# A change to a kernel

A Trainium2 kernel in raw Bass. Each change is traced through the code before it is run; then its result is given, and at the end why.

## The inputs

The reference program's inputs, by name, type and shape:

~~~text
x: float32 [10000, 128]
adj: float32 [10000, 10000]
L0_gnn_item_feat: float32 [10000, 128]
L0_gnn_W_item: float32 [128, 128]
L0_gnn_b_item: float32 [128]
L0_gnn_W_user: float32 [128, 128]
L0_gnn_b_user: float32 [128]
L0_ffn_Wg: float32 [128, 8]
L0_ffn_bg: float32 [8]
L0_ffn_bias: float32 [8]
L0_ffn_W1: float32 [8, 128, 256]
L0_ffn_b1: float32 [8, 256]
L0_ffn_W2: float32 [8, 256, 128]
L0_ffn_b2: float32 [8, 128]
~~~

## The kernel

This version passes the check below.

~~~python
from contextlib import ExitStack
import concourse.bass as bass
from concourse import mybir
F32 = mybir.dt.float32
F32R = mybir.dt.float32r
U32 = mybir.dt.uint32
ALU = mybir.AluOpType
ACT = mybir.ActivationFunctionType
P = 128
N = 10000
D = 128
E = 8
H = 256
HC = E * H // P
PER = P // E
BLOCK = 512
FULL = N // BLOCK
LAST = N - FULL * BLOCK
BLOCKS = FULL + 1
Q = 4
assert LAST > 0 and BLOCK == Q * P and LAST % (2 * Q) == 0
TILES = -(-N // P)
CHUNKS = [2] * 39 + [1]
CH = len(CHUNKS)
FIRST = [sum(CHUNKS[:c]) for c in range(CH + 1)]
RING, LO_RING = 5, 4
AHEAD_HI, AHEAD_LO = 4, 3
assert sum(CHUNKS) == TILES and CH % RING == 0 and CH % LO_RING == 0
GROUPS = -(-TILES // 4)
HR = 4
SR = 3
ITEMS = HR - 1
H_AHEAD = 3
H_MADE = [4 * (g - H_AHEAD) + 2 for g in range(GROUPS)]
QUARTER = HC * P // 4
EPS = 1e-5
TAIL = N - (TILES - 1) * P
QUAD = 32
assert 0 < TAIL <= QUAD and P == 4 * QUAD
CR = 4 * E
TURN_X1, TURN_LN, GATE, TURN_C, TURN_X, USER = 5, 13, 20, 30, 60, 70
LAYER1 = [31 + 4 * k for k in range(HC)]
LATE = [50 + round(3.67 * k) for k in range(HC)]
TO_SPLIT, TO_LAYER2 = 6, 16
W_LOAD = (0, 2, 4, 6, 8, 10, 16, 18)
W_SPLIT = (5, 7, 9, 11, 13, 15, 21, 22)
LOAD_X, LOAD_XT = 13, 33
assert LAYER1[-1] - TILES < TURN_LN and LATE[-1] - TILES < TURN_C < LAYER1[0]
assert max(LAYER1[-1], LATE[-1]) + TO_LAYER2 < TILES + LAYER1[0] + TO_LAYER2
C_ID, C_WU, C_WG, C_B1, C_BU, C_IOTA, C_END = 0, 128, 256, 264, 280, 281, 313
S_WI, S_B2, S_B2_LOW, S_SIGN, S_BG, S_BIAS, S_END = 0, 128, 256, 384, 385, 417, 449
def chunk_of(slot):
    return next(c for c in range(CH) if slot < FIRST[c + 1])
def width(b):
    return LAST if isinstance(b, int) and b == BLOCKS - 1 else BLOCK
def layer1_slots(b, age):
    late = isinstance(b, int) and b - age == FULL - 1
    return [s - (age - 1) * TILES for s in (LATE if late else LAYER1)]
def result_chunk(b):
    return chunk_of(layer1_slots(b, 2)[-1] + TO_LAYER2)
def build(nc, adjT, adjT_last, itemT, x, x_last, xT, xT_last, w1, w2, consts, item_bias, selector, start,
          outT, outT_last):
    with ExitStack() as ctx:
        def sb(name, shape, dt=F32):
            return ctx.enter_context(nc.sbuf_tensor(name, shape, dt))
        def ps(name):
            return ctx.enter_context(nc.psum_tensor(name, [P, BLOCK], F32))
        def sem(name):
            return ctx.enter_context(nc.semaphore(name))
        raw = sb("raw", [P, RING, max(CHUNKS) * BLOCK])
        adj_hi = sb("adj_hi", [P, RING, max(CHUNKS) * BLOCK], F32R)
        adj_lo = sb("adj_lo", [P, LO_RING, max(CHUNKS) * BLOCK], F32R)
        h_hi = sb("h_hi", [P, TILES, D], F32R)
        h_lo = sb("h_lo", [P, TILES, D], F32R)
        w1_hi = sb("w1_hi", [P, HC * P], F32R)
        w1_lo = sb("w1_lo", [P, HC * P], F32R)
        w2_hi = sb("w2_hi", [P, HC * P], F32R)
        w2_lo = sb("w2_lo", [P, HC * P], F32R)
        cst = sb("cst", [P, C_END])
        gate_bias = sb("gate_bias", [P, Q, E])
        select = sb("select", [CR, P], F32R)
        b2_both = sb("b2_both", [CR, D], F32R)
        rows = sb("rows", [P, Q, D])
        cols = sb("cols", [P, BLOCK])
        xT_sb = sb("xT_sb", [P, BLOCK])
        x1T = sb("x1T", [P, BLOCK])
        x1T_old = sb("x1T_old", [P, BLOCK])
        out_sb = sb("out_sb", [P, BLOCK])
        wu_hi = sb("wu_hi", [P, D], F32R)
        wu_lo = sb("wu_lo", [P, D], F32R)
        xln_hi = sb("xln_hi", [P, BLOCK], F32R)
        xln_lo = sb("xln_lo", [P, BLOCK], F32R)
        ln_hi = sb("ln_hi", [P, BLOCK], F32R)
        ln_lo = sb("ln_lo", [P, BLOCK], F32R)
        pre = sb("pre", [P, 2, BLOCK])
        hid_sb = sb("hid_sb", [P, HR, BLOCK])
        hid_hi = sb("hid_hi", [P, SR, BLOCK], F32R)
        hid_lo = sb("hid_lo", [P, SR, BLOCK], F32R)
        stats = sb("stats", [P, 2, Q, 6])
        moments = sb("moments", [P, 2, Q, 2])
        var_eps = sb("var_eps", [P, 2, Q])
        rstd = sb("rstd", [P, 2, Q])
        shift = sb("shift", [P, 2, Q])
        spacer = sb("spacer", [1, 1])
        minus_half = sb("minus_half", [P, Q])
        logits = sb("logits", [P, Q, E])
        top = sb("top", [P, Q, 8])
        top_at = sb("top_at", [P, Q, 8], U32)
        top_f = sb("top_f", [P, Q, 2])
        gap = sb("gap", [P, Q])
        egap = sb("egap", [P, Q])
        den = sb("den", [P, Q])
        wt = sb("wt", [P, 2, Q])
        hot = sb("hot", [P, 2, Q, E])
        comb = sb("comb", [P, Q, E])
        comb_hi = sb("comb_hi", [P, Q, E], F32R)
        comb_two = sb("comb_two", [P, Q, 2, 2 * E])
        combT = sb("combT", [CR, BLOCK], F32R)
        ident = cst[:, C_ID:C_ID + P]
        wuT = cst[:, C_WU:C_WU + D]
        wg = cst[:, C_WG:C_WG + E]
        b1 = cst[:, C_B1:C_B1 + HC]
        b_user = cst[:, C_BU:C_BU + 1]
        iota = cst[:, C_IOTA:C_IOTA + Q * E].rearrange("p (q e) -> p q e", q=Q)
        wiT = x1T[:, S_WI:S_WI + D]
        b2_raw = x1T[0:CR, S_B2:S_B2 + D]
        b2_low = x1T[0:CR, S_B2_LOW:S_B2_LOW + D]
        b2_sign = x1T[0:CR, S_SIGN:S_SIGN + 1]
        bg = x1T[:, S_BG:S_BG + Q * E].rearrange("p (q e) -> p q e", q=Q)
        bias = x1T[:, S_BIAS:S_BIAS + Q * E].rearrange("p (q e) -> p q e", q=Q)
        item_bc = hid_sb[:, ITEMS, :]
        w_raw = [hid_sb[:, i, :] for i in range(4)] + [out_sb[:, :], xT_sb[:, :]] * 2
        select_raw = x1T_old[0:CR, 0:P]
        acc = ps("acc")
        y = ps("y")
        hid = [ps(f"hid{i}") for i in range(2)]
        wgt = ps("wgt")
        turn_a = ps("turn_a")
        turn_b = ps("turn_b")
        start_loaded = sem("start_loaded")
        bias_loaded = sem("bias_loaded")
        const_loaded = sem("const_loaded")
        select_loaded = sem("select_loaded")
        item_loaded = [sem(f"item_loaded{i}") for i in range(ITEMS)]
        w_loaded = [sem(f"w_loaded{i}") for i in range(8)]
        select_made = sem("select_made")
        small_made = sem("small_made")
        half_made = sem("half_made")
        h_made = sem("h_made")
        h_full = sem("h_full")
        h_hi_made = sem("h_hi_made")
        h_lo_made = sem("h_lo_made")
        h_last_made = sem("h_last_made")
        w_hi_made = sem("w_hi_made")
        w_lo_made = sem("w_lo_made")
        raw_loaded = [sem(f"raw_loaded{i}") for i in range(RING)]
        hi_ready = sem("hi_ready")
        lo_ready = sem("lo_ready")
        chunk_used = sem("chunk_used")
        acc_read = sem("acc_read")
        x_loaded = sem("x_loaded")
        xT_loaded = sem("xT_loaded")
        x_stats = sem("x_stats")
        x_rstd = sem("x_rstd")
        x_shift = sem("x_shift")
        x_normed = sem("x_normed")
        x_turned = sem("x_turned")
        xln_hi_made = sem("xln_hi_made")
        xln_lo_made = sem("xln_lo_made")
        x1_ready = sem("x1_ready")
        x1_turned = sem("x1_turned")
        x1_stats = sem("x1_stats")
        x1_rstd = sem("x1_rstd")
        x1_shift = sem("x1_shift")
        x1_normed = sem("x1_normed")
        ln_turned = sem("ln_turned")
        ln_hi_made = sem("ln_hi_made")
        ln_cols = sem("ln_cols")
        ln_lo_made = sem("ln_lo_made")
        gate_done = sem("gate_done")
        router = sem("router")
        gap_ready = sem("gap_ready")
        egap_ready = sem("egap_ready")
        comb_ready = sem("comb_ready")
        comb_turned = sem("comb_turned")
        combT_ready = sem("combT_ready")
        wgt_done = sem("wgt_done")
        hid_done = sem("hid_done")
        pre_ready = sem("pre_ready")
        hid_ready = sem("hid_ready")
        hid_hi_made = sem("hid_hi_made")
        hid_lo_made = sem("hid_lo_made")
        hid_used = sem("hid_used")
        out_ready = sem("out_ready")
        old_ready = sem("old_ready")
        out_stored = sem("out_stored")
        ROUTER_STEPS = 11
        SMALL = 5
        def upto(b, age, per, i):
            return b * per + (i + 1 - age * per)
        def ln_parts(b, age):
            if isinstance(b, int) and b - age == BLOCKS - 1:
                return adj_hi[:, 0, 0:BLOCK], adj_lo[:, 0, 0:BLOCK]
            return ln_hi[:, :], ln_lo[:, :]
        def sum_bank(b, age):
            return acc if isinstance(b, int) and b - age == BLOCKS - 1 else y
        def before(b, age, k, ring):
            if k >= ring:
                return upto(b, age, HC, k - ring)
            if isinstance(b, int) and b == age:
                return None
            return upto(b, age, HC, max(j for j in range(HC) if j % ring == k) - HC)
        def quarter(i):
            return slice(i % 4 * QUARTER, (i % 4 + 1) * QUARTER)
        block = ctx.enter_context(nc.Block())
        @block.sync
        def _(sp):
            def of(full, last, b):
                if isinstance(b, int) and b == BLOCKS - 1:
                    return last
                return full[bass.ds(b, 1)].rearrange("a p n -> (a p) n")
            def load_items(g):
                if g >= ITEMS:
                    sp.wait_ge(h_made, g - ITEMS + 1)
                n = min(4, TILES - 4 * g) * P
                sp.dma_start(hid_sb[:, g % ITEMS, 0:n], itemT[:, 4 * g * P:4 * g * P + n])\
                  .then_inc(item_loaded[g % ITEMS], 16)
            def load_adj(b, c):
                w = width(b)
                sp.dma_start(raw[:, c % RING, 0:CHUNKS[c] * w],
                             of(adjT, adjT_last, b)[:, FIRST[c] * w:FIRST[c + 1] * w])\
                  .then_inc(raw_loaded[c % RING], 16)
            def load_x(b):
                w = width(b)
                if not (isinstance(b, int) and b == 0):
                    sp.wait_ge(ln_turned, b)
                sp.dma_start(rows[0:w // Q, :, :].rearrange("p q d -> p (q d)"), of(x, x_last, b))\
                  .then_inc(x_loaded, 16)
            def load_xT(b):
                w = width(b)
                if not (isinstance(b, int) and b == 0):
                    sp.wait_ge(x1_ready, b)
                if isinstance(b, int) and b == 1:
                    sp.wait_ge(w_lo_made, 8)
                sp.dma_start(xT_sb[:, 0:w], of(xT, xT_last, b)).then_inc(xT_loaded, 16)
            def store(b, age):
                w = width(b - age)
                sp.wait_ge(out_ready, b - (age - 1))
                sp.dma_start(of(outT, outT_last, b - age), out_sb[:, 0:w]).then_inc(out_stored, 16)
            def iteration(b, adj, next_adj, old):
                for c in range(CH):
                    if c + RING < CH and adj:
                        sp.wait_ge(lo_ready, upto(b, 0, CH, c))
                        load_adj(b, c + RING)
                    elif c + RING >= CH and next_adj:
                        sp.wait_ge(lo_ready, upto(b, 0, CH, c))
                        load_adj(b + 1, c + RING - CH)
                    if adj and c == LOAD_X:
                        load_x(b)
                    if adj and c == LOAD_XT:
                        load_xT(b)
                    if old and c == result_chunk(b) + 3:
                        store(b, 2)
                    if isinstance(b, int) and b == 0:
                        for g in range(ITEMS + H_AHEAD, GROUPS):
                            if c == chunk_of(H_MADE[g - ITEMS]):
                                load_items(g)
                    if isinstance(b, int) and b == 1 and c in W_LOAD:
                        i = W_LOAD.index(c)
                        if i == 0:
                            sp.wait_ge(h_full, GROUPS)
                        if i == 5:
                            sp.wait_ge(x1_ready, 1)
                        if i >= 6:
                            sp.wait_ge(w_lo_made, i - 1)
                        sp.dma_start(w_raw[i], (w1, w2)[i // 4][:, quarter(i)]).then_inc(w_loaded[i], 16)
            sp.dma_start(x1T[:, 0:S_END], start).then_inc(start_loaded, 16)
            load_items(0)
            sp.dma_start(item_bc, item_bias).then_inc(bias_loaded, 16)
            load_adj(0, 0)
            load_items(1)
            load_items(2)
            sp.dma_start(cst[:, :], consts).then_inc(const_loaded, 16)
            sp.dma_start(select_raw, selector).then_inc(select_loaded, 16)
            for c in range(1, RING):
                load_adj(0, c)
                if c <= H_AHEAD:
                    load_items(ITEMS - 1 + c)
            iteration(0, True, True, False)
            iteration(1, True, True, False)
            with sp.Fori(2, BLOCKS - 2) as b:
                iteration(b, True, True, True)
            iteration(BLOCKS - 2, True, True, True)
            iteration(BLOCKS - 1, True, False, True)
            store(BLOCKS, 2)
            store(BLOCKS + 1, 2)
            sp.wait_ge(out_stored, 16 * BLOCKS)
        @block.tensor
        def _(pe):
            def product(out, hi, lo, m_hi, m_lo, start, stop):
                pe.matmul(out, hi, m_hi, start=start, stop=False)
                pe.matmul(out, hi, m_lo, start=False, stop=False)
                return pe.matmul(out, lo, m_hi, start=False, stop=stop)
            def make_h(g):
                if g == 0:
                    pe.wait_ge(start_loaded, 16)
                if g >= 2:
                    pe.wait_ge(h_full, g - 1)
                pe.wait_ge(item_loaded[g % ITEMS], 16 * (g // ITEMS + 1))
                for t in range(min(4, TILES - 4 * g)):
                    mm = pe.matmul(hid[g % 2][:, t * D:(t + 1) * D], hid_sb[:, g % ITEMS, t * P:(t + 1) * P], wiT,
                                   start=True, stop=True)
                mm.then_inc(h_made, 1)
            def turn(out, source, rows_in, done):
                for q in range(Q):
                    mm = pe.transpose(out(q), source(q), ident[0:rows_in, 0:rows_in])
                mm.then_inc(done, 1)
            def adj_tile(b, t):
                w = width(b)
                c = chunk_of(t)
                i = t - FIRST[c]
                if isinstance(b, int) and b == 0 and t % 4 == 0:
                    pe.wait_ge(h_hi_made, t // 4 + 1)
                    pe.wait_ge(h_lo_made, t // 4 + 1)
                if isinstance(b, int) and b == 0 and t == TILES - 1:
                    pe.wait_ge(h_last_made, 1)
                if i == 0:
                    pe.wait_ge(hi_ready, upto(b, 0, CH, c))
                    pe.wait_ge(lo_ready, upto(b, 0, CH, c))
                at = slice(i * w, (i + 1) * w)
                if t < TILES - 1:
                    mm = product(acc[:, 0:w], h_hi[:, t, :], h_lo[:, t, :],
                                 adj_hi[:, c % RING, at], adj_lo[:, c % LO_RING, at], start=(t == 0), stop=False)
                else:
                    mm = pe.matmul(acc[:, 0:w], h_hi[:, t, :], adj_hi[:, c % RING, at], start=False, stop=True)
                if i == CHUNKS[c] - 1:
                    mm.then_inc(chunk_used, 1)
            def gate(b, age):
                u = width(b - age) // Q
                pe.wait_ge(ln_cols, upto(b, age, 1, 0))
                for q in range(Q):
                    mm = pe.matmul(turn_a[0:u, q * E:(q + 1) * E], cols[:, q * u:(q + 1) * u], wg,
                                   start=True, stop=True)
                mm.then_inc(gate_done, 1)
            def layer1(b, age, k):
                w = width(b - age)
                if k == 0:
                    pe.wait_ge(w_lo_made, 4)
                    pe.wait_ge(ln_lo_made, upto(b, age, 1, 0))
                if before(b, age, k, 2) is not None:
                    pe.wait_ge(pre_ready, before(b, age, k, 2))
                at = slice(k * P, (k + 1) * P)
                ln = ln_parts(b, age)
                product(hid[k % 2][:, 0:w], w1_hi[:, at], w1_lo[:, at], ln[0][:, 0:w], ln[1][:, 0:w],
                        start=True, stop=True).then_inc(hid_done, 1)
            def spread_weights(b, age):
                w = width(b - age)
                pe.wait_ge(combT_ready, upto(b, age, 1, 0))
                if not (isinstance(b, int) and b == age):
                    pe.wait_ge(hid_ready, upto(b, age, HC, -1))
                pe.matmul(wgt[:, 0:w], select[:, :], combT[:, 0:w], start=True, stop=True).then_inc(wgt_done, 1)
            def layer2(b, age, k):
                w = width(b - age)
                total = sum_bank(b, age)[:, 0:w]
                if k == 0:
                    if not (isinstance(b, int) and b in (1, BLOCKS)):
                        pe.wait_ge(out_ready, upto(b, 2, 1, 0))
                    pe.matmul(total, b2_both[:, :], combT[:, 0:w], start=True, stop=False)
                pe.wait_ge(hid_lo_made, upto(b, age, HC, k))
                at = slice(k * P, (k + 1) * P)
                if isinstance(b, int) and b == age:
                    pe.wait_ge(w_lo_made, 5 + k // (HC // 4))
                product(total, w2_hi[:, at], w2_lo[:, at], hid_hi[:, k % SR, 0:w], hid_lo[:, k % SR, 0:w],
                        start=False, stop=(k == HC - 1)).then_inc(hid_used, 1)
            def iteration(b, adj, prev, old):
                w = width(b)
                u = width(b - 1) // Q
                for s in range(TILES):
                    if isinstance(b, int) and b == 0 and s in H_MADE:
                        make_h(H_MADE.index(s))
                    if prev and s == TURN_X1:
                        pe.wait_ge(x1_ready, upto(b, 1, 1, 0))
                        turn(lambda q: turn_a[0:u, q * D:(q + 1) * D],
                             lambda q: x1T[:, q * u:(q + 1) * u], P, x1_turned)
                    if prev and s == TURN_LN:
                        pe.wait_ge(x1_normed, upto(b, 1, 1, 0))
                        turn(lambda q: turn_b[:, q * u:(q + 1) * u], lambda q: rows[0:u, q, :], u, ln_turned)
                    if prev and s == GATE:
                        gate(b, 1)
                    if prev and s == TURN_C:
                        pe.wait_ge(comb_ready, upto(b, 1, 1, 0))
                        turn(lambda q: turn_b[0:CR, q * u:(q + 1) * u],
                             lambda q: comb_two[0:u, q, :, :].rearrange("p r e -> p (r e)"), u, comb_turned)
                    for age in (1, 2):
                        for k, slot in enumerate(layer1_slots(b, age)):
                            if (prev, old)[age - 1] and slot == s:
                                layer1(b, age, k)
                            if prev and age == 1 and k == 0 and slot + 1 == s:
                                spread_weights(b, age)
                            if (prev, old)[age - 1] and slot + TO_LAYER2 == s:
                                layer2(b, age, k)
                    if adj and s == TURN_X:
                        pe.wait_ge(x_normed, upto(b, 0, 1, 0))
                        turn(lambda q: turn_a[:, q * (w // Q):(q + 1) * (w // Q)],
                             lambda q: rows[0:w // Q, q, :], w // Q, x_turned)
                    if adj and s == USER:
                        pe.wait_ge(xln_lo_made, upto(b, 0, 1, 0))
                        if isinstance(b, int) and b == 0:
                            pe.wait_ge(small_made, SMALL)
                        product(acc[:, 0:w], wu_hi[:, :], wu_lo[:, :], xln_hi[:, 0:w], xln_lo[:, 0:w],
                                start=False, stop=False)
                    if adj:
                        if s == 0 and prev:
                            pe.wait_ge(acc_read, upto(b, 1, 1, 0))
                        adj_tile(b, s)
            for g in range(H_AHEAD):
                make_h(g)
            pe.wait_ge(const_loaded, 16)
            iteration(0, True, False, False)
            pe.wait_ge(select_made, 1)
            iteration(1, True, True, False)
            with pe.Fori(2, BLOCKS - 1) as b:
                iteration(b, True, True, True)
            iteration(BLOCKS - 1, True, True, True)
            iteration(BLOCKS, False, True, True)
            iteration(BLOCKS + 1, False, False, True)
        @block.scalar
        def _(act):
            def copy(out, in_):
                return act.activation(out, in_, ACT.Copy)
            def hi(b, c):
                act.wait_ge(raw_loaded[c % RING], b * (16 * CH // RING) + 16 * (c // RING + 1))
                if not (isinstance(b, int) and b == 0 and c < RING):
                    act.wait_ge(chunk_used, b * CH + (c - RING + 1))
                n = CHUNKS[c] * width(b)
                copy(adj_hi[:, c % RING, 0:n], raw[:, c % RING, 0:n]).then_inc(hi_ready, 1)
            def h_hi_part(g):
                n = min(4, TILES - 4 * g)
                act.wait_ge(h_full, g + 1)
                copy(h_hi[:, 4 * g:4 * g + n, :].rearrange("p t d -> p (t d)"),
                     pre[:, g % 2, 0:n * D]).then_inc(h_hi_made, 1)
            def normalise(source, i, u, done):
                for q in range(Q):
                    last = act.activation(rows[0:u, q, :], source(q), ACT.Identity,
                                          bias=shift[0:u, i, q:q + 1], scale=rstd[0:u, i, q:q + 1])
                last.then_inc(done, 1)
            def relu_hidden(b, age, k):
                w = width(b - age)
                act.wait_ge(hid_done, upto(b, age, HC, k))
                if before(b, age, k, 2) is not None:
                    act.wait_ge(hid_ready, before(b, age, k, 2))
                act.activation(pre[:, k % 2, 0:w], hid[k % 2][:, 0:w], ACT.Relu,
                               bias=b1[:, k:k + 1]).then_inc(pre_ready, 1)
            def split_hidden(b, age, k):
                w = width(b - age)
                act.wait_ge(hid_ready, upto(b, age, HC, k))
                if before(b, age, k, SR) is not None:
                    act.wait_ge(hid_used, before(b, age, k, SR))
                copy(hid_hi[:, k % SR, 0:w], hid_sb[:, k % HR, 0:w]).then_inc(hid_hi_made, 1)
            def iteration(b, adj, next_adj, prev, old):
                w = width(b)
                wp = width(b - 1)
                for c in range(CH):
                    if isinstance(b, int) and b == 0:
                        for g in range(H_AHEAD, GROUPS):
                            if c == chunk_of(H_MADE[g]):
                                h_hi_part(g)
                    if adj and c == CH - 1:
                        act.wait_ge(chunk_used, upto(b, 0, CH, CH - 1))
                        act.activation(cols[:, 0:w], acc[:, 0:w], ACT.Relu, bias=b_user).then_inc(acc_read, 1)
                    if adj and c + AHEAD_HI < CH:
                        hi(b, c + AHEAD_HI)
                    elif next_adj and c + AHEAD_HI >= CH:
                        hi(b + 1, c + AHEAD_HI - CH)
                    if isinstance(b, int) and b == 1 and c in W_SPLIT:
                        i = W_SPLIT.index(c)
                        act.wait_ge(w_loaded[i], 16)
                        copy((w1_hi, w2_hi)[i // 4][:, quarter(i)], w_raw[i]).then_inc(w_hi_made, 1)
                    if prev and c == chunk_of(TURN_LN) - 1:
                        act.wait_ge(x1_shift, upto(b, 1, 1, 0))
                        normalise(lambda q: turn_a[0:wp // Q, q * D:(q + 1) * D], 0, wp // Q, x1_normed)
                    if prev and c == chunk_of(TURN_LN):
                        act.wait_ge(ln_turned, upto(b, 1, 1, 0))
                        copy(ln_parts(b, 1)[0][:, 0:wp], turn_b[:, 0:wp]).then_inc(ln_hi_made, 1)
                        copy(cols[:, 0:wp], turn_b[:, 0:wp]).then_inc(ln_cols, 1)
                    if prev and c == chunk_of(GATE) + 2:
                        act.wait_ge(gap_ready, upto(b, 1, 1, 0))
                        act.activation(egap[:, :], gap[:, :], ACT.Exp).then_inc(egap_ready, 1)
                    if prev and c == chunk_of(TURN_C):
                        act.wait_ge(comb_turned, upto(b, 1, 1, 0))
                        copy(combT[:, 0:wp], turn_b[0:CR, 0:wp]).then_inc(combT_ready, 1)
                    for age in (1, 2):
                        for k, slot in enumerate(layer1_slots(b, age)):
                            if (prev, old)[age - 1] and FIRST[c] <= slot < FIRST[c + 1]:
                                relu_hidden(b, age, k)
                            if (prev, old)[age - 1] and FIRST[c] <= slot + TO_SPLIT < FIRST[c + 1]:
                                split_hidden(b, age, k)
                    if adj and c == chunk_of(TURN_X) - 3:
                        act.wait_ge(x_shift, upto(b, 0, 1, 0))
                        normalise(lambda q: rows[0:w // Q, q, :], 1, w // Q, x_normed)
                    if adj and c == chunk_of(TURN_X):
                        act.wait_ge(x_turned, upto(b, 0, 1, 0))
                        copy(xln_hi[:, 0:w], turn_a[:, 0:w]).then_inc(xln_hi_made, 1)
            hi(0, 0)
            for g in range(H_AHEAD):
                h_hi_part(g)
            for c in range(1, AHEAD_HI):
                hi(0, c)
            act.wait_ge(select_loaded, 16)
            copy(select[:, :], select_raw).then_inc(select_made, 1)
            act.wait_ge(start_loaded, 16)
            copy(b2_both[:, :], b2_raw).then_inc(small_made, 1)
            act.wait_ge(const_loaded, 16)
            copy(wu_hi[:, :], wuT).then_inc(small_made, 1)
            iteration(0, True, True, False, False)
            iteration(1, True, True, True, False)
            with act.Fori(2, BLOCKS - 2) as b:
                iteration(b, True, True, True, True)
            iteration(BLOCKS - 2, True, True, True, True)
            iteration(BLOCKS - 1, True, False, True, True)
            iteration(BLOCKS, False, False, True, True)
            iteration(BLOCKS + 1, False, False, False, True)
        @block.gpsimd
        def _(pool):
            def root(i, steps, count, rooted):
                pool.wait_ge(steps, count)
                pool.tensor_tensor(rstd[:, i, :], var_eps[:, i, :], minus_half[:, :], ALU.pow).then_inc(rooted, 1)
            def split_hidden(b, age, k):
                w = width(b - age)
                pool.wait_ge(hid_hi_made, upto(b, age, HC, k))
                pool.tensor_tensor(hid_lo[:, k % SR, 0:w], hid_sb[:, k % HR, 0:w], hid_hi[:, k % SR, 0:w],
                                   ALU.subtract).then_inc(hid_lo_made, 1)
            def h_lo_part(g):
                n = min(4, TILES - 1 - 4 * g)
                pool.wait_ge(h_hi_made, g + 1)
                pool.tensor_tensor(h_lo[:, 4 * g:4 * g + n, :].rearrange("p t d -> p (t d)"),
                                   pre[:, g % 2, 0:n * D],
                                   h_hi[:, 4 * g:4 * g + n, :].rearrange("p t d -> p (t d)"),
                                   ALU.subtract).then_inc(h_lo_made, 1)
            def w_lo_part(i):
                pool.wait_ge(w_hi_made, i + 1)
                pool.tensor_tensor((w1_lo, w2_lo)[i // 4][:, quarter(i)], w_raw[i],
                                   (w1_hi, w2_hi)[i // 4][:, quarter(i)], ALU.subtract).then_inc(w_lo_made, 1)
            def iteration(b, adj, prev, old):
                for s in range(TILES):
                    if isinstance(b, int) and b == 0:
                        if s in H_MADE:
                            h_lo_part(H_MADE.index(s))
                    if isinstance(b, int) and b == 1:
                        for i, c in enumerate(W_SPLIT):
                            if s == FIRST[c]:
                                w_lo_part(i)
                    if prev and s == TURN_X1:
                        root(0, x1_stats, upto(b, 1, 3, 2), x1_rstd)
                    for age in (1, 2):
                        for k, slot in enumerate(layer1_slots(b, age)):
                            if (prev, old)[age - 1] and slot + TO_SPLIT == s:
                                split_hidden(b, age, k)
                    if adj and s == TURN_X - 10:
                        root(1, x_stats, upto(b, 0, 3, 2), x_rstd)
            pool.memset(minus_half[:, :], -0.5).then_inc(half_made, 1)
            pool.wait_ge(half_made, 1)
            for g in range(H_AHEAD):
                h_lo_part(g)
            iteration(0, True, False, False)
            iteration(1, True, True, False)
            with pool.Fori(2, BLOCKS - 1) as b:
                iteration(b, True, True, True)
            iteration(BLOCKS - 1, True, True, True)
            iteration(BLOCKS, False, True, True)
            iteration(BLOCKS + 1, False, False, True)
        @block.vector
        def _(dve):
            def lo(b, c):
                dve.wait_ge(hi_ready, upto(b, 0, CH, c))
                if not (isinstance(b, int) and b == 0 and c < LO_RING):
                    dve.wait_ge(chunk_used, b * CH + (c - LO_RING + 1))
                w = width(b)
                n = (CHUNKS[c] - (c == CH - 1)) * w
                if n > 0:
                    last = dve.tensor_tensor(adj_lo[:, c % LO_RING, 0:n], raw[:, c % RING, 0:n],
                                             adj_hi[:, c % RING, 0:n], ALU.subtract)
                if c == CH - 1:
                    low = slice(2 * QUAD, P)
                    last = dve.tensor_tensor(adj_hi[low, c % RING, n:n + w], raw[low, c % RING, n:n + w],
                                             adj_hi[low, c % RING, n:n + w], ALU.subtract)
                last.then_inc(lo_ready, 1)
            def h_with_bias(g):
                n = min(4, TILES - 4 * g) * D
                dve.wait_ge(h_made, g + 1)
                if g == 0:
                    dve.wait_ge(bias_loaded, 16)
                if g >= 2:
                    dve.wait_ge(h_lo_made, g - 1)
                dve.tensor_tensor(pre[:, g % 2, 0:n], hid[g % 2][:, 0:n], item_bc[:, 0:n], ALU.add)\
                   .then_inc(h_full, 1)
            def h_last_tile():
                g = GROUPS - 1
                at = TILES - 1 - 4 * g
                dve.wait_ge(h_hi_made, GROUPS)
                for low in (slice(QUAD, 2 * QUAD), slice(3 * QUAD, P)):
                    last = dve.tensor_tensor(h_hi[low, TILES - 1, :], pre[low, g % 2, at * D:(at + 1) * D],
                                             h_hi[low, TILES - 1, :], ALU.subtract)
                last.then_inc(h_last_made, 1)
            def carry_wait():
                dve.memset(spacer[:, :], 0.0)
            def moments_of(source, i, u, b, age, steps):
                for q in range(Q):
                    last = dve.bn_stats(stats[0:u, i, q, :], source(q))
                last.then_inc(steps, 1)
                dve.wait_ge(steps, upto(b, age, 3, 0))
                carry_wait()
                for q in range(Q):
                    last = dve.bn_aggr(moments[0:u, i, q, :], stats[0:u, i, q, :])
                last.then_inc(steps, 1)
                dve.wait_ge(steps, upto(b, age, 3, 1))
                dve.tensor_scalar(var_eps[0:u, i, :], moments[0:u, i, :, 1], EPS, None, ALU.add).then_inc(steps, 1)
            def shift_of(i, u, b, age, rooted, done):
                dve.wait_ge(rooted, upto(b, age, 1, 0))
                dve.scalar_tensor_tensor(out=shift[0:u, i, :], in0=moments[0:u, i, :, 0], scalar=-1.0,
                                         in1=rstd[0:u, i, :], op0=ALU.mult, op1=ALU.mult).then_inc(done, 1)
            def wide(v):
                return v.broadcast_to([P, Q, E])
            def twice(v):
                return v.unsqueeze(2).broadcast_to([P, Q, 2, E])
            def router_steps(b, age, step):
                def then(instruction):
                    nonlocal step
                    step += 1
                    instruction.then_inc(router, 1)
                    dve.wait_ge(router, upto(b, age, ROUTER_STEPS, step - 1))
                return then
            def route_top(b, age):
                then = router_steps(b, age, 0)
                u = width(b - age) // Q
                dve.wait_ge(gate_done, upto(b, age, 1, 0))
                then(dve.tensor_tensor(logits[0:u, :, :], turn_a[0:u, 0:Q * E].rearrange("p (q e) -> p q e", q=Q),
                                       gate_bias[0:u, :, :], ALU.add))
                carry_wait()
                for q in range(Q):
                    last = dve.max(top[:, q, :], logits[:, q, :])
                then(last)
                dve.tensor_tensor(gap[:, :], top[:, :, 1], top[:, :, 0], ALU.subtract).then_inc(gap_ready, 1)
                for q in range(Q):
                    last = dve.max_index(top_at[:, q, :], top[:, q, :], logits[:, q, :])
                then(last)
                then(dve.tensor_copy(top_f[:, :, :], top_at[:, :, 0:2]))
                for j in range(2):
                    last = dve.tensor_tensor(hot[:, j, :, :], iota, wide(top_f[:, :, j:j + 1]), ALU.is_equal)
                last.then_inc(router, 1)
            def route_weights(b, age):
                then = router_steps(b, age, 5)
                dve.wait_ge(egap_ready, upto(b, age, 1, 0))
                then(dve.tensor_scalar(den[:, :], egap[:, :], 1.0, None, ALU.add))
                then(dve.reciprocal(wt[:, 0, :], den[:, :]))
                then(dve.tensor_tensor(wt[:, 1, :], egap[:, :], wt[:, 0, :], ALU.mult))
                for j in range(2):
                    last = dve.tensor_tensor(hot[:, j, :, :], hot[:, j, :, :],
                                             wide(wt[:, j, :].unsqueeze(2)), ALU.mult)
                then(last)
                then(dve.tensor_tensor(comb[:, :, :], hot[:, 0, :, :], hot[:, 1, :, :], ALU.add))
                then(dve.tensor_copy(comb_hi[:, :, :], comb[:, :, :]))
                hi = twice(comb_hi[:, :, :].bitcast(F32))
                dve.tensor_copy(comb_two[:, :, :, 0:E], hi)
                dve.tensor_tensor(comb_two[:, :, :, E:2 * E], twice(comb[:, :, :]), hi,
                                  ALU.subtract).then_inc(comb_ready, 1)
            def weigh(b, age, k):
                w = width(b - age)
                dve.wait_ge(pre_ready, upto(b, age, HC, k))
                if k == 0:
                    dve.wait_ge(wgt_done, upto(b, age, 1, 0))
                if before(b, age, k, HR) is not None:
                    dve.wait_ge(hid_lo_made, before(b, age, k, HR))
                dve.tensor_tensor(hid_sb[:, k % HR, 0:w], pre[:, k % 2, 0:w], wgt[:, 0:w],
                                  ALU.mult).then_inc(hid_ready, 1)
            def result(b, age):
                w = width(b - age)
                dve.wait_ge(hid_used, upto(b, age, HC, HC - 1))
                dve.wait_ge(old_ready, upto(b, age, 1, 0))
                if not (isinstance(b, int) and b == age):
                    dve.wait_ge(out_stored, upto(b, age + 1, 16, 15))
                dve.tensor_tensor(out_sb[:, 0:w], sum_bank(b, age)[:, 0:w], x1T_old[:, 0:w], ALU.add).then_inc(out_ready, 1)
            def keep_x1(b, age):
                w = width(b - age)
                if not (isinstance(b, int) and b == age):
                    dve.wait_ge(out_ready, upto(b, age + 1, 1, 0))
                dve.wait_ge(x1_ready, upto(b, age, 1, 0))
                dve.tensor_copy(x1T_old[:, 0:w], x1T[:, 0:w]).then_inc(old_ready, 1)
            def iteration(b, adj, next_adj, prev, old):
                w = width(b)
                u = width(b - 1) // Q
                for c in range(CH):
                    if isinstance(b, int) and b == 0:
                        for g in range(H_AHEAD, GROUPS):
                            if c == chunk_of(H_MADE[g]):
                                h_with_bias(g)
                    if adj and c + AHEAD_LO < CH:
                        lo(b, c + AHEAD_LO)
                    elif next_adj and c + AHEAD_LO >= CH:
                        lo(b + 1, c + AHEAD_LO - CH)
                    if isinstance(b, int) and b == 0 and c == chunk_of(H_MADE[-1]):
                        h_last_tile()
                    if prev and c == chunk_of(TURN_X1):
                        dve.wait_ge(x1_turned, upto(b, 1, 1, 0))
                        moments_of(lambda q: turn_a[0:u, q * D:(q + 1) * D], 0, u, b, 1, x1_stats)
                    if prev and c == chunk_of(TURN_X1) + 1:
                        shift_of(0, u, b, 1, x1_rstd, x1_shift)
                    if prev and c == chunk_of(TURN_LN) + 1:
                        dve.wait_ge(ln_cols, upto(b, 1, 1, 0))
                        ln = ln_parts(b, 1)
                        dve.tensor_tensor(ln[1][:, 0:Q * u], cols[:, 0:Q * u], ln[0][:, 0:Q * u], ALU.subtract)\
                           .then_inc(ln_lo_made, 1)
                    if prev and c == chunk_of(GATE) + 1:
                        route_top(b, 1)
                    if prev and c == chunk_of(GATE) + 2:
                        route_weights(b, 1)
                    for age in (1, 2):
                        for k, slot in enumerate(layer1_slots(b, age)):
                            if (prev, old)[age - 1] and FIRST[c] <= slot < FIRST[c + 1]:
                                weigh(b, age, k)
                    if old and c == result_chunk(b) + 1:
                        result(b, 2)
                    if prev and c == result_chunk(b) + 2:
                        keep_x1(b, 1)
                    if adj and c == chunk_of(TURN_X) - 6:
                        dve.wait_ge(x_loaded, upto(b, 0, 16, 15))
                        moments_of(lambda q: rows[0:w // Q, q, :], 1, w // Q, b, 0, x_stats)
                    if adj and c == chunk_of(TURN_X) + 1:
                        dve.wait_ge(xln_hi_made, upto(b, 0, 1, 0))
                        dve.tensor_tensor(xln_lo[:, 0:w], turn_a[:, 0:w], xln_hi[:, 0:w], ALU.subtract)\
                           .then_inc(xln_lo_made, 1)
                    if adj and c == chunk_of(TURN_X) - 5:
                        shift_of(1, w // Q, b, 0, x_rstd, x_shift)
                if adj:
                    dve.wait_ge(acc_read, upto(b, 0, 1, 0))
                    if prev:
                        dve.wait_ge(old_ready, upto(b, 1, 1, 0))
                    dve.wait_ge(xT_loaded, upto(b, 0, 16, 15))
                    dve.tensor_tensor(x1T[:, 0:w], cols[:, 0:w], xT_sb[:, 0:w], ALU.add).then_inc(x1_ready, 1)
            dve.memset(var_eps[:, :, :], 1.0)
            dve.memset(logits[:, :, :], 0.0)
            h_with_bias(0)
            h_with_bias(1)
            lo(0, 0)
            h_with_bias(2)
            for c in range(1, AHEAD_LO):
                lo(0, c)
            dve.wait_ge(start_loaded, 16)
            dve.tensor_tensor(gate_bias[:, :, :], bg, bias, ALU.add).then_inc(small_made, 1)
            dve.wait_ge(small_made, 3)
            dve.tensor_tensor(wu_lo[:, :], wuT, wu_hi[:, :], ALU.subtract).then_inc(small_made, 1)
            dve.scalar_tensor_tensor(out=b2_both[:, :], in0=b2_both[:, :], scalar=b2_sign, in1=b2_low,
                                     op0=ALU.mult, op1=ALU.add).then_inc(small_made, 1)
            iteration(0, True, True, False, False)
            iteration(1, True, True, True, False)
            iteration(2, True, True, True, True)
            with dve.Fori(3, BLOCKS - 2) as b:
                iteration(b, True, True, True, True)
            iteration(BLOCKS - 2, True, True, True, True)
            iteration(BLOCKS - 1, True, False, True, True)
            iteration(BLOCKS, False, False, True, True)
            iteration(BLOCKS + 1, False, False, False, True)
def kernel(**inputs):
    import numpy as np
    import concourse.bacc as bacc
    from concourse.bass_utils import run_bass_kernel_spmd as run
    a = {k: np.asarray(v) for k, v in inputs.items()}
    x, adj = a["x"], a["adj"]
    f32 = np.float32
    def by_block(v, layout):
        full = [layout(v[b * BLOCK:(b + 1) * BLOCK]) for b in range(FULL)]
        return np.stack(full), layout(v[FULL * BLOCK:])
    def items_padded(v):
        t = np.zeros((TILES * P, v.shape[1]), f32)
        t[:N - TAIL] = v[:N - TAIL]
        for row in range(N - TAIL, TILES * P, QUAD):
            t[row:row + TAIL] = v[N - TAIL:]
        return t
    def adj_layout(v):
        t = items_padded(v.T)
        return t.reshape(TILES, P, len(v)).transpose(1, 0, 2).reshape(P, TILES * len(v))
    adj_t, adj_t_last = by_block(adj, adj_layout)
    x_rows, x_rows_last = by_block(x, lambda v: v.reshape(Q, -1, D).transpose(1, 0, 2).reshape(-1, Q * D))
    x_t, x_t_last = by_block(x, lambda v: v.T)
    item_t = items_padded(a["L0_gnn_item_feat"]).T
    consts = np.zeros((P, C_END), f32)
    consts[:, C_ID:C_ID + P] = np.eye(P, dtype=f32)
    consts[:, C_WU:C_WU + D] = a["L0_gnn_W_user"].T
    consts[:, C_WG:C_WG + E] = a["L0_ffn_Wg"]
    consts[:, C_B1:C_B1 + HC] = a["L0_ffn_b1"].reshape(E, HC, PER).transpose(0, 2, 1).reshape(P, HC)
    consts[:, C_BU] = a["L0_gnn_b_user"]
    consts[:, C_IOTA:C_IOTA + Q * E] = np.tile(np.arange(E, dtype=f32), Q)
    start = np.zeros((P, S_END), f32)
    start[:, S_WI:S_WI + D] = a["L0_gnn_W_item"].T
    for row in range(0, CR, E):
        start[row:row + E, S_B2:S_B2 + D] = a["L0_ffn_b2"]
        if row >= 2 * E:
            start[row:row + E, S_B2_LOW:S_B2_LOW + D] = a["L0_ffn_b2"]
    start[0:CR, S_SIGN] = [1.0] * (2 * E) + [-1.0] * (2 * E)
    start[:, S_BG:S_BG + Q * E] = np.tile(a["L0_ffn_bg"], Q)
    start[:, S_BIAS:S_BIAS + Q * E] = np.tile(a["L0_ffn_bias"], Q)
    selector = np.zeros((CR, P), f32)
    for e in range(E):
        selector[[e, E + e], e * PER:(e + 1) * PER] = 1.0
    arrays = {
        "adjT": adj_t,
        "adjT_last": adj_t_last,
        "itemT": item_t,
        "x": x_rows,
        "x_last": x_rows_last,
        "xT": x_t,
        "xT_last": x_t_last,
        "w1": a["L0_ffn_W1"].reshape(E, D, HC, PER).transpose(1, 2, 0, 3).reshape(D, HC * P),
        "w2": a["L0_ffn_W2"].reshape(E, HC, PER, D).transpose(0, 2, 1, 3).reshape(P, HC * D),
        "consts": consts,
        "item_bias": np.tile(a["L0_gnn_b_item"], (P, 4)),
        "selector": selector,
        "start": start,
    }
    nc = bacc.Bacc("TRN2", target_bir_lowering=False, num_devices=1, dynamic_dma_scratch_size=1024)
    feed, args = {}, []
    for name, array in arrays.items():
        feed[name + "_dram"] = np.ascontiguousarray(array)
        args.append(nc.dram_tensor(name + "_dram", array.shape, F32, kind="ExternalInput").ap())
    for name, shape in (("outT_dram", (FULL, D, BLOCK)), ("outT_last_dram", (D, LAST))):
        args.append(nc.dram_tensor(name, shape, F32, kind="ExternalOutput").ap())
    build(nc, *args)
    r = run(nc, [feed], core_ids=[0])
    out_t = r.results[0]["outT_dram"].reshape(FULL, D, BLOCK)
    last_t = r.results[0]["outT_last_dram"].reshape(D, LAST)
    return np.concatenate([out_t.transpose(0, 2, 1).reshape(FULL * BLOCK, D), last_t.T], axis=0)
~~~

## The check

Each version is built for the chip and then run in the instruction-level simulator with its race detector on. The run must end, and the outputs must be finite and agree with the reference within bounds. A version can fail by a data race, a semaphore race, a deadlock, NaN or inf, wrong values, a read of memory that it has not written, or a refusal by the build. The simulator fills memory that was never written with NaN and refuses most reads of bytes that still belong to an earlier tile. The race detector takes semaphore waits and drains, with what follows from them, as order. Queue order serves between TensorE's matmuls and transposes, except in the row-tile case below; on another engine it does not order a compute instruction's write after an earlier compute instruction's read, whatever the distance. It also counts as data races, when nothing orders them, two engines on one PSUM bank and 32-partition quadrant, reads included; two matmuls from different row tiles of one tiling mode into one bank and quadrant; and two Pool instructions in which different Q7 cores both read or both write the same 16 partitions, the cores being counted from each operand's start partition. A wait on an engine's compute instruction covers its earlier compute instructions. Most reads of SBUF or PSUM bytes last written under another tensor's name are refused, padding included.

## Change 1, to the kernel above

~~~diff
--- before.py
+++ after.py
@@ -56,6 +56,8 @@
 def layer1_slots(b, age):
     late = isinstance(b, int) and b - age == FULL - 1
     return [s - (age - 1) * TILES for s in (LATE if late else LAYER1)]
+def after_adj(b):
+    return isinstance(b, int) and b >= BLOCKS
 def result_chunk(b):
     return chunk_of(layer1_slots(b, 2)[-1] + TO_LAYER2)
 def build(nc, adjT, adjT_last, itemT, x, x_last, xT, xT_last, w1, w2, consts, item_bias, selector, start,
@@ -554,7 +556,7 @@
                         root(0, x1_stats, upto(b, 1, 3, 2), x1_rstd)
                     for age in (1, 2):
                         for k, slot in enumerate(layer1_slots(b, age)):
-                            if (prev, old)[age - 1] and slot + TO_SPLIT == s:
+                            if (prev, old)[age - 1] and slot + TO_SPLIT == s and not after_adj(b):
                                 split_hidden(b, age, k)
                     if adj and s == TURN_X - 10:
                         root(1, x_stats, upto(b, 0, 3, 2), x_rstd)
@@ -673,6 +675,12 @@
                     dve.wait_ge(hid_lo_made, before(b, age, k, HR))
                 dve.tensor_tensor(hid_sb[:, k % HR, 0:w], pre[:, k % 2, 0:w], wgt[:, 0:w],
                                   ALU.mult).then_inc(hid_ready, 1)
+            def split_hidden(b, age, k):
+                w = width(b - age)
+                dve.wait_ge(hid_hi_made, upto(b, age, HC, k))
+                dve.wait_ge(hid_lo_made, upto(b, age, HC, k - 1))
+                dve.tensor_tensor(hid_lo[:, k % SR, 0:w], hid_sb[:, k % HR, 0:w], hid_hi[:, k % SR, 0:w],
+                                  ALU.subtract).then_inc(hid_lo_made, 1)
             def result(b, age):
                 w = width(b - age)
                 dve.wait_ge(hid_used, upto(b, age, HC, HC - 1))
@@ -718,6 +726,8 @@
                         for k, slot in enumerate(layer1_slots(b, age)):
                             if (prev, old)[age - 1] and FIRST[c] <= slot < FIRST[c + 1]:
                                 weigh(b, age, k)
+                            if (prev, old)[age - 1] and FIRST[c] <= slot + TO_SPLIT < FIRST[c + 1] and after_adj(b):
+                                split_hidden(b, age, k)
                     if old and c == result_chunk(b) + 1:
                         result(b, 2)
                     if prev and c == result_chunk(b) + 2:
~~~

### Trace

1. The hunks in order.
- New helper `after_adj(b)`: true only for integer b >= 20.
- Pool: `split_hidden` is skipped when `after_adj(b)`. This touches `hid_lo` and `hid_lo_made`.
- Vector: a new `split_hidden` waits on `hid_hi_made` and `hid_lo_made`, reads `hid_sb` and `hid_hi`, writes `hid_lo` and increments `hid_lo_made`.
- Vector iteration: it is called after `weigh` inside the same age and k loops.

2. Is every split made exactly once? FULL=19, LAST=272, BLOCKS=20, HC=16, TILES=79. Symbolic b gives False, so loops stay with Pool. Block 18 uses LATE = 50,54,57,61,65,68,72,76,79,83,87,90,94,98,101,105. Its split slots are 56,60,63,67,71,74,78 for k=0..6, on Pool in b=19. k=7 falls at 82, slot 3 of b=20, on Vector; k=8..15 fall at 6,10,14,17,21,25,28,32. Block 19 uses 37+4k: k=0..10 (to 77) in b=20, and k=11..15 at 2,6,10,14,18 in b=21. Each falls in one chunk, and negative slots match none. No split is lost or doubled.

3. Can the two producers mix counts on `hid_lo_made`? For b=20, age 2, k=7 the first wait is 320+8-32=296 on `hid_hi_made`. The second is 295 on `hid_lo_made`, which is 288+7, Pool's k=6. Vector therefore adds 296 only after Pool's last increment. Block 19's k=0 waits 304, Vector's own count; k=11 in b=21 waits 316 and 315. Counts up to 295 can come only from Pool, and later ones only from Vector. That closes the semaphore question.

4. Does the new write to `hid_lo[k % 3]` overtake a matmul? The scalar split runs `act.wait_ge(hid_used, before(b, age, k, SR))` before incrementing `hid_hi_made`, which Vector awaits. `hid_used` k-3 covers the matmul that read the slot, and that matmul awaited the old Pool or Vector write. Across blocks, k=0 uses j=15, count 304. The write is ordered.

5. Are the reads ordered? Vector's `hid_sb` write raises `hid_ready`; scalar waits for it before `hid_hi_made`, and Vector waits for that. A later `weigh` overwrites `hid_sb[k % 4]` only after `hid_lo_made` for k-4: b=20 block 19, k=0 needs 301, which is block 18's k=12. The later `hid_hi` copy waits for `hid_used`, after layer2 waited for `hid_lo_made`. Own-queue hazards thus have semaphores.

6. Does Vector now block something needed by its own wait? Early in b=20: split 7 in chunk 1 needs scalar split 7 and layer2(4) at tensor slot 2, whose low part came from Pool. The tensor engine is not yet at TURN_X1, slot 5. Chunk 2 then awaits that turn. Split 8 in chunk 3 needs layer2(5) at slot 5; split 9 in chunk 5 needs layer2(6) at 9; split 10 in chunk 7 needs layer2(7) at 13, after the turn fed by scalar's chunk 5. None needs a later Vector command.

7. Middle: splits 11..15 sit in chunks 8,10,12,14,16 and need layer2(8..12) at 16,20,24,27,31. Router work in chunks 11 and 12 needs the gate at 20 and scalar's Exp; both precede split 13's wait. Chunk 15's `weigh` k=0 needs `wgt_done` at tensor slot 32. Before it, layer2(12) at 31 needs split 12, already in chunk 10.

8. Is the block handover a cycle? Scalar split 0 of block 19, chunk 18, waits for `hid_used` 304, layer2(15) at slot 42. The tensor engine needs splits 13, 14 and 15, all issued by chunk 16, and layer1(2) at 39 needs only `pre_ready` for k=0. Vector's split 0 is in chunk 18, behind those. No cycle.

9. Steady state: weigh k+1, split k, weigh k+2 fall in chunks 17+2k, 18+2k, 19+2k, and scalar has the same order. Scalar split k needs layer2(k-3) at slot 35+4k, issued ahead of layer1(k+1) there. At the end, b=21 has weigh 12..15 in chunks 0,2,4,6 and splits 11..15 in chunks 1,3,5,7,9; the result is in chunk 15. This finishes.

10. What did Pool lose? In b=20 it keeps `root`, which waits for `x1_stats`. Vector reaches those stats only after the tensor turn, which follows the previous `x1_normed`; the prior `rstd` readers are done. The removed waits did not guard it.

11. Operands: all three are SBUF from partition 0, widths 512 or 272, within written ranges. The F32R output subtraction has the same form as `adj_lo`. No PSUM bank is added. The Trainium skill's PSUM page has VectorE read one PSUM tensor at most; none is used here.

12. The riskiest access is Vector's first `hid_lo` write at k=7 with its increment. It closes through `hid_hi_made` 296 and the `hid_lo_made` 295 wait. The forecast is a pass.

Verdict before the run: it passes the check (chance of passing: 94 in 100).

### Result

The version passed the check.

## Why change 1 passed

A near version failed with a data race:

~~~text
RaceCondition: Single-core race (core 0)
WRITE(hid_lo) without proper synchronization with prior op WRITE(hid_lo) which is Pool instruction #368, but this WRITE is only synchronized with Pool instructions through #367.
Prior Instruction I-4604 :  PL TensorTensor wait:S[hid_hi_made]>=295 out=[dt.float32r@hid_lo_set:[[1536, 128], [1, 512]]] in=[dt.float32@hid_sb_set+1024:[[2048, 128], [1, 512]], dt.float32r@hid_hi_set:[[1536, 128], [1, 512]]] op=AluOpType.subtract  update:S[hid_lo_made]++1
[cut]
~~~

From that version to this one:

~~~diff
--- before.py
+++ after.py
@@ -727,5 +727,5 @@
                             if (prev, old)[age - 1] and FIRST[c] <= slot < FIRST[c + 1]:
                                 weigh(b, age, k)
-                            if (prev, old)[age - 1] and FIRST[c] <= slot + TO_SPLIT + 1 < FIRST[c + 1] and after_adj(b):
+                            if (prev, old)[age - 1] and FIRST[c] <= slot + TO_SPLIT < FIRST[c + 1] and after_adj(b):
                                 split_hidden(b, age, k)
                     if old and c == result_chunk(b) + 1:
~~~

The delicate point is the handover of `hid_lo` and `hid_lo_made` from Pool to Vector at the boundary between b=19 and b=20.

For block 18, k=6 has slot 72. With `TO_SPLIT` it reaches 78, the last slot of b=19, so Pool makes it as increment 295. In b=20 the same k gives -7 + 6 = -1, which no chunk contains. Vector therefore starts at k=7, in slot 3. Both engines use the same offset, so every split is made once. The line `dve.wait_ge(hid_lo_made, upto(b, age, HC, k - 1))` then asks for 295, which only Pool's k=6 completes.

The near version used `slot + TO_SPLIT + 1` on Vector alone. There k=6 gives 0, inside chunk 0, so Vector splits k=6 a second time. That duplicate waits for `hid_lo_made` 294, one short of Pool's k=6.

The message fits: the prior Pool write waits for `hid_hi_made` 295, writes `hid_lo` at offset 0 (6 % 3 = 0) and reads `hid_sb` at +1024 (6 % 4 = 2). The later write is ordered only through Pool #367, not #368. The message leaves out the later instruction, so its identity is likely, derived from the code. The deciding rule, that two writes need an order between them, is the checker's, as the message states.

The trace in hindsight. The forecast was right. Steps 2 and 3 decided it: the slot count gives each split one owner, and the wait for 295 orders Vector's first write after Pool's k=6. The pass settles, for the simulator, the open doubts about a wait cycle in steps 6 to 9 and about Pool's removed waits in step 10. No step rested on left-out lines. The trace did not single out how narrow the boundary is: k=6 misses b=20 by one slot. A run on a chip is not run.

To carry over. When part of a pipelined loop's work moves to another engine at an iteration boundary, compute the slot of the last item kept and the first item taken with both engines' own conditions. Then check that the new engine's first wait count covers the old engine's last increment.
